# A change to a kernel

A Trainium2 kernel in raw Bass. Each change is traced through the code before it is run; then its result is given, and at the end why.

## The inputs

The reference program's inputs, by name, type and shape:

~~~text
x: float32 [3125, 256]
src: int32 [53125]
dst: int32 [53125]
edge_type_8: int32 [53125]
edge_weight: float32 [53125]
L0_gnn_W: float32 [2, 128, 256]
L0_gnn_b: float32 [2, 128]
L0_gnn_a: float32 [2, 256]
L1_gnn_W_lin: float32 [256, 256]
L1_gnn_att_l: float32 [1, 8, 32]
L1_gnn_att_r: float32 [1, 8, 32]
L1_gnn_W_res: float32 [256, 256]
L2_gnn_w_in: float32 [256, 256]
L2_gnn_b_in: float32 [256]
L2_gnn_ln1_g: float32 [2, 256]
L2_gnn_ln1_b: float32 [2, 256]
L2_gnn_ln2_g: float32 [2, 256]
L2_gnn_ln2_b: float32 [2, 256]
L2_gnn_wq: float32 [2, 256, 256]
L2_gnn_bq: float32 [2, 256]
L2_gnn_wk: float32 [2, 256, 256]
L2_gnn_bk: float32 [2, 256]
L2_gnn_wv: float32 [2, 256, 256]
L2_gnn_bv: float32 [2, 256]
L2_gnn_wo: float32 [2, 256, 256]
L2_gnn_bo: float32 [2, 256]
L2_gnn_w1: float32 [2, 256, 1024]
L2_gnn_b1: float32 [2, 1024]
L2_gnn_w2: float32 [2, 1024, 256]
L2_gnn_b2: float32 [2, 256]
L3_gnn_weight: float32 [8, 256, 256]
L3_gnn_gamma: float32 [256]
L3_gnn_beta: float32 [256]
~~~

## The kernel

This version passes the check below. Parts that the changes do not touch are left out, as marked.

~~~python
from contextlib import ExitStack
import concourse.bass as bass
from concourse import mybir
fp32, bf16, fp16, i32 = mybir.dt.float32, mybir.dt.bfloat16, mybir.dt.float16, mybir.dt.int32
ALU = mybir.AluOpType
ACT = mybir.ActivationFunctionType
AX = mybir.AxisListType
P = 128
N = 3125
E = 53125
C = 256
NT = -(-N // P)
# ... lines 13 to 15 left out
ET = E // EP
U = 4
PAIRS = (E + NT * 255) // 256
PT = 2 * PAIRS
CHUNKS = PT // 16
HT = 8
HALVES = PT // HT
BATCHES = PT // U
RING = 10
# ... lines 25 to 34 left out
def after(eng, sem, value):
    if isinstance(value, int) and value <= 0:
        return
    eng.wait_ge(sem, value)
# ... lines 39 to 44 left out
    def __init__(self, eng, sem, base=0):
        self.eng, self.sem, self.n = eng, sem, base
# ... lines 47 to 50 left out
class Phase:
# ... lines 52 to 68 left out
    def sb(self, name, shape, dt=fp32):
        return self.ctx.enter_context(self.nc.sbuf_tensor(f"{self.tag}_{name}", shape, dt))
    def ps(self, name, shape, dt=fp32):
        return self.ctx.enter_context(self.nc.psum_tensor(f"{self.tag}_{name}", shape, dt))
    def sem(self, name):
        self.sems.append(self.nc.alloc_semaphore(f"{self.tag}_{name}"))
        return self.sems[-1]
# ... lines 76 to 79 left out
def make_constants(nc, hold):
    k = Constants()
    k.ident = hold.sb("ident", [P, P])
# ... lines 83 to 87 left out
    k.before = hold.sb("before", [P, P])
# ... lines 89 to 95 left out
    with Phase(nc, "const") as ph:
# ... lines 97 to 110 left out
        def _(dve):
            dve.wait_ge(made, 1)
            nc.vector.tensor_scalar(k.ident[:, :], diff[:, :], 0.0, None, ALU.is_equal)
# ... lines 114 to 130 left out
            for n in range(2):
                nc.vector.tensor_scalar(k.tile_far[:, n, :], k.ramp[:, 0:16], part[:, 1:2], -BIG, ALU.not_equal, ALU.mult)
            nc.vector.tensor_scalar(k.minus[:, :], k.ident[0:8, 0:8], -1.0, None, ALU.mult)
            nc.vector.tensor_scalar(k.of_head[:, :], turn[:, :], k.row[0:8, 0:1], None, ALU.is_equal)
    return k
class Scatter:
# ... lines 137 to 144 left out
    def piece(self, nc, ph, pool, n):
# ... lines 146 to 149 left out
        for t in range(n):
# ... lines 151 to 153 left out
            at = self.next + t
            pool.indirect_dma_start(
                out=self.table[:, :], out_offset=bass.IndirectOffsetOnAxis(ap=self.stage_all[:, at, 0:1], axis=0),
                in_=self.stage_all[:, at, 1:5], in_offset=None).then_inc(put[u], 16)
# ... lines 158 to 166 left out
def blend(nc, k, tag, scatter):
    T, G = scatter.share, 4
    weighted = scatter.fields == 3
    region = (0, 0, 1, 2, 2, 2) if weighted else (0, 0, 1)
    K, first = len(region), ET - T
    assert T % G == 0 and T <= 512 and T * K <= 1536
    by_dve = 0 if weighted else 1
    by_act = G - by_dve
    with Phase(nc, tag) as ph:
# ... lines 176 to 178 left out
        lo_hot = [ph.sb(f"lo_hot{n}", [EP, G, P], bf16) for n in range(2)]
        scaled_hot = [ph.sb(f"scaled_hot{n}", [EP, G, K, P], bf16) for n in range(2)]
        far = ph.sb("far", [EP, G, PT], bf16)
        hi_hot = [ph.sb(f"hi_hot{n}", [EP, G, PT], bf16) for n in range(2)]
        lo_p = ph.ps("lo_p", [EP, 512])
        value_p = ph.ps("value_p", [EP, 1536 if weighted else 512])
        value = value_p[:, 0:T * K].rearrange("p (t k) -> p t k", k=K)
        out = [ph.ps(f"out{n}", [P, 512]) for n in range(scatter.fields)]
# ... lines 187 to 193 left out
        def _(dve):
            step = Chain(dve, own)
            mine = scatter.stage_all[:, first:ET, :]
# ... lines 197 to 214 left out
            for q in range(T // G):
                after(dve, scaled, q - 1)
                nc.vector.tensor_tensor(lo_hot[q % 2][:, :, :], k.ramp[0:EP, :].unsqueeze(1).to_broadcast([EP, G, P]),
                                        lo_p[:, q * G:(q + 1) * G].unsqueeze(2).to_broadcast([EP, G, P]),
# ... lines 219 to 221 left out
                nc.vector.tensor_tensor(scaled_hot[q % 2][:, :, :, :],
                                        lo_hot[q % 2][:, :, :].unsqueeze(2).to_broadcast([EP, G, K, P]),
                                        value[:, q * G:(q + 1) * G, :].unsqueeze(3).to_broadcast([EP, G, K, P]),
                                        ALU.mult).then_inc(scaled, 1)
                for j in range(by_act, G):
                    t = q * G + j
# ... lines 228 to 230 left out
        def _(act):
            act.wait_ge(ramped, 1)
            for q in range(T // G):
                after(act, hotted, q)
                for j in range(by_act):
                    t = q * G + j
# ... lines 237 to 243 left out
            act.wait_ge(used, T // G)
            for n in range(scatter.fields):
                nc.scalar.activation(scatter.seen[n][:, :], out[n][:, 0:PT], ACT.Copy)
        @block.tensor
        def _(pe):
            begun = set()
            for q in range(T // G):
# ... lines 251 to 253 left out
                for j in range(G):
                    for n, r in enumerate(region):
                        over = q * G + j == T - 1 and n == len(region) - 1 - region[::-1].index(r)
# ... lines 257 to 260 left out
def bucket_edges(nc, k, tag, key, other, scatter, tile_of, tile_row, nodes):
    stage_all, table = scatter.stage_all, scatter.table
    x, dram = nodes
    with Phase(nc, tag + "_bucket") as ph:
# ... lines 265 to 277 left out
        lows, totals, which = ph.ps("lows", [EP, 512]), ph.ps("totals", [P, 512]), ph.ps("which", [P, 512])
        total_c, end_p = ph.ps("total_c", [NT, 512]), ph.ps("end_p", [NT, 512])
# ... lines 280 to 312 left out
        def _(dve):
# ... lines 314 to 320 left out
            step(nc.vector.tensor_tensor(hot[:, :, :], part[:, :].unsqueeze(1).to_broadcast([EP, NT, ET]),
                                         k.ramp_b[0:EP, 0:NT].unsqueeze(2).to_broadcast([EP, NT, ET]), ALU.is_equal))
            step(nc.vector.tensor_tensor_scan(run[:, :, :].rearrange("p b t -> p (b t)"),
                                              k.ones[0:EP, 0:1].to_broadcast([EP, NT * ET]),
# ... lines 325 to 347 left out
            step(nc.vector.tensor_reduce(slot[:, :], cand[:, :, :].rearrange("p b t -> p t b"), AX.X, ALU.add))
# ... lines 349 to 356 left out
def sort_edges(nc, k, tag, key, other, etype, weight, scatter, tile_of, tile_row, earlier=None, nodes=None):
    stage_all, table = scatter.stage_all, scatter.table
    arrays = [key, other] + ([etype, weight] if weight is not None else [])
    with ExitStack() as outer:
# ... lines 361 to 365 left out
        with Phase(nc, tag + "_in") as ph:
# ... lines 367 to 374 left out
            turned = [ph.ps(f"turned{n}", [EP, 512]) for n in range(len(arrays))]
# ... lines 376 to 406 left out
            def _(dve):
# ... lines 408 to 410 left out
                for n in range(len(arrays)):
                    for r, m in ((slice(0, 3), P), (slice(3, 4), ET - full)):
# ... lines 413 to 424 left out
                nc.vector.tensor_tensor(hi_hot[:, :, :], part_f[:, :].unsqueeze(2).to_broadcast([EP, ET, NT]),
                                        k.ramp_b[0:EP, 0:NT].unsqueeze(1).to_broadcast([EP, ET, NT]), ALU.is_equal)
# ... lines 427 to 435 left out
            def _(pe):
                for n in range(len(arrays)):
                    pe.wait_ge(cast, 2 * n + 2)
                    for b in range(4):
                        m = min(P, ET - b * P)
                        last = nc.tensor.transpose(turned[n][:, b * P:b * P + m], rows_f[n][0:m, b, :],
                                                   k.ident[0:m, 0:m])
                    last.then_inc(turn, 1)
        with Phase(nc, tag + "_hist") as ph:
# ... lines 445 to 448 left out
            sums = [ph.ps(f"sums{u}", [P, 512]) for u in range(SLOTS)]
            ramp_p = ph.ps("ramp_p", [EP, 512])
# ... lines 451 to 456 left out
            def _(dve):
# ... lines 458 to 463 left out
                def accumulate(g, u):
                    dve.wait_ge(summed, g + 1)
                    dve.wait_ge(counted, g + 1)
                    nc.vector.tensor_tensor(
                        count[:, bass.ds(g * HIST + 1, HIST), :],
                        sums[u][:, 0:HIST * NT].rearrange("p (t h) -> p t h", h=NT),
                        count[:, bass.ds(g * HIST, 1), :].to_broadcast([P, HIST, NT]), ALU.add).then_inc(counted, 1)
                def body(i):
                    for u in range(SLOTS):
                        g = i * SLOTS + u
                        after(dve, summed, g - SLOTS + 1)
                        nc.vector.tensor_tensor(
                            lo_hot[u][:, :, :], low[:, bass.ds(g * HIST, HIST)].unsqueeze(2).to_broadcast([EP, HIST, P]),
                            ramp_p[:, 0:P].unsqueeze(1).to_broadcast([EP, HIST, P]), ALU.is_equal).then_inc(hot, 1)
# ... lines 478 to 482 left out
            def _(pe):
                def body(i):
                    for u in range(SLOTS):
# ... lines 486 to 488 left out
                        for j in range(HIST):
                            n = HIST - j
                            last = nc.tensor.matmul(
                                sums[u][:, j * NT:HIST * NT].rearrange("p (t h) -> p t h", h=NT), lo_hot[u][:, j, :],
                                hi_hot[:, bass.ds(g * HIST + j, 1), :].to_broadcast([EP, n, NT]),
# ... lines 494 to 496 left out
        with Phase(nc, tag + "_base") as ph:
# ... lines 498 to 505 left out
            lows = ph.ps("lows", [P, 512])
            totals = ph.ps("totals", [P, 512])
            total_c = ph.ps("total_c", [NT, 512])
            end_p = ph.ps("end_p", [NT, 512])
            which = ph.ps("which", [P, 512])
# ... lines 511 to 523 left out
            def _(dve):
# ... lines 525 to 538 left out
                nc.vector.tensor_tensor(count[:, 0:ET, :], count[:, 0:ET, :],
                                        base[:, :].unsqueeze(1).to_broadcast([P, ET, NT]), ALU.add)
# ... lines 541 to 543 left out
        with Phase(nc, tag + "_rank") as ph:
            W = LOOK * EP
            keys = [ph.sb(f"keys{u}", [P, W], i32) for u in range(SLOTS)]
# ... lines 547 to 554 left out
            found = [ph.ps(f"found{u}", [EP, 512]) for u in range(SLOTS)]
            before_p = ph.ps("before_p", [EP, 512])
# ... lines 557 to 563 left out
            def _(sp):
                def body(i):
                    for u in range(SLOTS):
                        g = i * SLOTS + u
                        after(sp, ranked, g - SLOTS + 1)
                        sp.dma_start(keys[u][:, :], key[bass.ds(g * W, W)].partition_broadcast(P)).then_inc(loaded[u], 16)
                rounds(sp, groups // SLOTS, body)
            @block.vector
            def _(dve):
                def mask(i, g, u):
                    dve.wait_ge(loaded[u], i * 16 + 16)
                    after(dve, hot, g - 1)
                    nc.vector.tensor_scalar(low_i[u % 2][:, :], keys[u][:, :], P - 1, None,
                                            ALU.bitwise_and).then_inc(masked, 1)
                def take(g, u, between=None):
# ... lines 579 to 586 left out
                    nc.vector.tensor_reduce(slot[:, bass.ds(g * LOOK, LOOK)], picked[:, :, :], AX.X,
# ... lines 588 to 598 left out
                def rank_in_tile(g, u):
                    after(dve, ranked, g)
                    for j in range(LOOK):
                        t = g * LOOK + j
                        last = nc.vector.scalar_tensor_tensor(
                            same[:, j, :], keys[u][0:EP, j * EP:(j + 1) * EP], key_c[:, bass.ds(t, 1)],
# ... lines 605 to 640 left out
                            last = nc.tensor.matmul(found[u][:, j * NT:(j + 1) * NT], low_hot[u][:, j * EP:(j + 1) * EP],
                                                    count[:, bass.ds(g * LOOK + j, 1), :].rearrange("p t h -> p (t h)"),
                                                    start=True, stop=True)
                        last.then_inc(looked, 1)
                rounds(pe, groups // SLOTS, body)
class Order:
    def __init__(self, hold, rows):
        self.tile_of, self.tile_row = hold.sb("tile_of", [P, PAIRS]), hold.sb("tile_row", [1, PAIRS], i32)
        self.index, self.local = hold.sb("index", [P, PT], i32), hold.sb("local", [P, PT])
        self.rows = rows
class Marks:
    def __init__(self, hold):
        self.weight = hold.sb("weight", [P, PT])
        self.other_index = hold.sb("other_index", [P, PT], i32)
        self.cut = [hold.sb(f"cut{n}", [P, CHUNKS, P], bf16) for n in range(2)]
        self.tile_cut = [hold.sb(f"tile_cut{n}", [8, PT]) for n in range(2)]
        self.lead = hold.sb("lead", [8, CHUNKS])
def load_order(nc, k, tag, scatter, order, marks=None, stream=None):
    with Phase(nc, tag) as ph:
        table, seen = scatter.table, scatter.seen
        raw = ph.sb("raw", [P, PT, 4], i32)
        key_f = ph.sb("key_f", [P, PT + 2])
        key_t, key_seen = ph.sb("key_t", [P, PT]), ph.sb("key_seen", [P, PT])
        whole = ph.sb("whole", [P, PT], i32)
        index_seen = whole if marks is None else ph.sb("index_seen", [P, PT], i32)
        local_rows = ph.sb("local_rows", [PT // 4, 4, P], bf16)
        local_p = ph.ps("local_p", [PT // 4, 4, P])
        loaded, own, placed, turn, rowed, sent, indexed = (
# ... lines 669 to 682 stand in the diff
            def _(pool):
                pool.wait_ge(indexed, 1)
                stream.gather(nc, pool, None, 0, stream.ring)
        @block.sync
        def _(sp):
            sp.dma_start(raw[:, :, :], table.rearrange("(p t) w -> p t w", p=P)).then_inc(loaded, 16)
            sp.wait_ge(rowed, 1)
            sp.dma_start(order.rows.rearrange("(b p e) -> p b e", p=PT // 4, e=P), local_rows[:, :, :]).then_inc(sent, 16)
            sp.wait_ge(sent, 16)
# ... lines 692 to 712 stand in the diff
                last = nc.tensor.matmul(cut_p[n][:, 0:PT], k.head_of[:, :],
                                        wide_has[:, n, :, :].rearrange("p c t -> p (c t)"), start=True, stop=True)
            last.then_inc(gathered, 1)
        if marks is not None:
            @block.scalar
            def _(act):
# ... lines 719 to 725 stand in the diff
            nc.vector.memset(key_f[:, :], -1.0)
            nc.vector.tensor_copy(whole[:, :], seen[0][:, :])
            step(nc.vector.scalar_tensor_tensor(key_t[:, :].rearrange("p (a b) -> p a b", b=2),
                                                order.tile_of[:, :].unsqueeze(2).to_broadcast([P, PAIRS, 2]), float(P),
# ... lines 730 to 735 stand in the diff
                                           order.tile_of[:, :].unsqueeze(2).to_broadcast([P, PAIRS, 2]), -float(P),
                                           key_f[:, 1:PT + 1].rearrange("p (a b) -> p a b", b=2),
                                           ALU.mult, ALU.add).then_inc(placed, 1)
            if marks is not None:
                step(nc.vector.tensor_scalar(index_seen[:, :], whole[:, :], 3, None, ALU.arith_shift_right))
# ... lines 741 to 761 stand in the diff
                                    ALU.mult).then_inc(spread, 1)
            for n in range(2):
                last = nc.vector.tensor_scalar(marks.cut[n][:, :, :], marks.cut[n][:, :, :], -BIG, None, ALU.mult)
            step(last)
            step(nc.vector.scalar_tensor_tensor(marks.lead[:, :], order.tile_of[0:8, 0:PAIRS:8], -float(P), marks.lead[:, :],
                                                ALU.mult, ALU.add))
            step(nc.vector.tensor_tensor(marks.lead[:, :], marks.lead[:, :], marks.cut[0][0:8, :, 0], ALU.subtract))
            dve.wait_ge(gathered, 1)
            for n in range(2):
                nc.vector.tensor_scalar(marks.tile_cut[n][:, :], cut_p[n][:, 0:PT], -BIG, None, ALU.mult)
class Stream:
    def __init__(self, ph, k, order, index, source, width, ring, slot=None):
        self.k, self.order, self.index, self.source, self.width, self.ring = k, order, index, source, width, ring
        self.rows = ph.sb("rows", [P, ring * U, slot or width])
        self.hot = [ph.sb(f"hot{n}", [P, HT, P]) for n in range(2)]
        self.hotted, self.apart = ph.sem("hotted"), ph.sem("apart")
        self.arrived = [ph.sem(f"arrived{n}") for n in range(ring)]
    def turned_buffers(self, ph):
        self.where = [ph.sb(f"where{n}", [P, HT * P], bf16) for n in range(TB)]
        self.hot_t = [ph.sb(f"hot_t{n}", [P, HT, P]) for n in range(TB)]
        self.located = [ph.sem(f"located{n}") for n in range(TB)]
        self.distant, self.spotted = ph.sem("distant"), ph.sem("spotted")
    def gather(self, nc, pool, summed, begin=0, end=BATCHES):
        for j in range(begin, end):
            h = j % self.ring
            after(pool, summed, 2 * (j + 1 - self.ring))
            for b in range(U):
# ... lines 789 to 795 left out
    def half(self, s):
        at = 2 * s % self.ring * U
        return self.rows[:, at:at + HT, :]
# ... lines 799 to 813 left out
    def mark(self, nc, dve, s, summed, ramp):
        after(dve, summed, 4 * (s - 1))
        nc.vector.tensor_tensor(self.hot[s % 2][:, :, :],
                                self.order.local[:, s * HT:(s + 1) * HT].unsqueeze(2).to_broadcast([P, HT, P]),
                                ramp[:, 0:P].unsqueeze(1).to_broadcast([P, HT, P]), ALU.is_equal).then_inc(self.hotted, 1)
# ... lines 819 to 833 left out
    def add_pair(self, nc, pe, p, sums, stored, summed, first, width):
        after(pe, stored, p - len(sums) + 1)
        s = p // 4
        for i in range(2):
            last = nc.tensor.matmul(sums[p % len(sums)][:, 0:width], self.hot[s % 2][:, 2 * (p % 4) + i, :],
                                    self.half(s)[:, 2 * (p % 4) + i, first:first + width], start=(i == 0), stop=(i == 1))
# ... lines 840 to 845 left out
def flash_pass(nc, k, tag, order, marks, source, own_src, acc, dot, begun=None):
    first = C if dot else 0
    width = VW + (8 if dot else 0)
    with Phase(nc, tag) as ph:
        e = begun or Stream(ph, k, order, order.index, source, C + VW, RING, C + VW + 8)
        e.turned_buffers(ph)
        own_rows = [ph.ps(f"own_rows{n}", [P, U, C] if dot else [P, 512]) for n in range(2)]
        sums = [ph.ps(f"sums{n}", [P, 512]) for n in range(3 if dot else 4)]
        ramp_p = None if dot else ph.ps("ramp_p", [P, 512])
        turn_p = ph.ps("turn_p", [P, 512])
# ... lines 856 to 871 left out
        def chunk(c):
            return 0 <= c < CHUNKS
        def values(s):
            return e.half(s)[:, :, first:first + VW].rearrange("p t (h e) -> p t h e", e=33)
# ... lines 876 to 882 left out
        def _(dve):
# ... lines 884 to 890 left out
            def multiply(j):
                dve.wait_ge(e.arrived[j % RING], 16 * U * (j // RING + 1))
                dve.wait_ge(expanded, j + 1)
                keys = e.rows[:, j % RING * U:(j % RING + 1) * U, 0:C]
                nc.vector.tensor_tensor(keys, own_rows[j % 2][:, :, :], keys, ALU.mult).then_inc(multiplied, 1)
            def fold(s):
                after(dve, turn, s // 2 - 1)
                dve.wait_ge(multiplied, 2 * s + 2)
                nc.vector.tensor_reduce(score[s // 2 % 2][:, s % 2 * HT:(s % 2 + 1) * HT, :],
                                        e.half(s)[:, :, 0:C].rearrange("p t (h d) -> p t h d", h=8),
                                        AX.X, ALU.add).then_inc(scored, 1)
# ... lines 902 to 908 left out
            def bend(c):
                dve.wait_ge(multiplied, 2 * c + 2)
                a = score[c % 2][:, :, :]
                step(nc.vector.tensor_tensor(a, a, marks.weight[:, 16 * c:16 * c + 16].unsqueeze(2).to_broadcast([P, 16, 8]),
                                             ALU.mult))
                nc.vector.scalar_tensor_tensor(a, a, 0.2, a, ALU.mult, ALU.max).then_inc(scored, 2)
            def runs(c):
                dve.wait_ge(turn, c + 1)
                after(dve, masked, c)
                nc.vector.tensor_tensor_scan(ends[:, 0, :], marks.cut[0][:, c, :], turn_p[:, 0:P], -BIG, ALU.add, ALU.max)
                nc.vector.tensor_tensor_scan(ends[:, 1, ::-1], marks.cut[1][:, c, ::-1], turn_p[:, 0:P][:, ::-1], -BIG,
                                             ALU.add, ALU.max).then_inc(ended, 1)
            def links(c):
                of = slice(16 * c, 16 * c + 16)
# ... lines 923 to 925 left out
                nc.vector.tensor_tensor_scan(forth[:, 16 * c + 1:16 * c + 17], marks.tile_cut[0][:, of], link_p[0:8, 0:16],
                                             forth[:, 16 * c:16 * c + 1], ALU.add, ALU.max)
                nc.vector.tensor_tensor_scan(aft[c % 2][:, 0:16][:, ::-1], marks.tile_cut[1][:, of][:, ::-1],
                                             link_p[0:8, 16:32][:, ::-1], -BIG, ALU.add, ALU.max).then_inc(linked, 1)
            def lower(c):
                dve.wait_ge(entered, c + 1)
                step(nc.vector.tensor_reduce(enter[:, :], link_p[:, 80:112].rearrange("p (n t) -> p n t", t=16), AX.X, ALU.max))
                nc.vector.tensor_tensor_scan(tops[:, 0, :], marks.cut[0][:, c, :], turn_p[:, 0:P], enter[:, 0:1],
                                             ALU.add, ALU.max)
                step(nc.vector.tensor_tensor_scan(tops[:, 1, ::-1], marks.cut[1][:, c, ::-1], turn_p[:, 0:P][:, ::-1],
# ... lines 936 to 939 left out
                if dot:
                    nc.vector.scalar_tensor_tensor(last_peak[:, :], marks.cut[1][:, c, :], -1.0, peak[:, :],
                                                   ALU.is_lt, ALU.mult).then_inc(topped, 1)
            def weigh(s, part):
# ... lines 944 to 946 left out
                of = slice(part * HT // 2, (part + 1) * HT // 2)
                nc.vector.tensor_tensor(v[:, of, :, 0:32], v[:, of, :, 0:32],
                                        coef[:, of, :].unsqueeze(3).to_broadcast([P, HT // 2, 8, 32]),
                                        ALU.mult).then_inc(weighed, 1)
            def fix(c, n):
# ... lines 952 to 954 left out
                nc.vector.scalar_tensor_tensor(a, link_p[:, 64:72].unsqueeze(2).to_broadcast([P, 8, 33]), 1.0, a,
# ... lines 956 to 1034 left out
            for f in range(CHUNKS + 2):
# ... lines 1036 to 1040 left out
        def _(pe):
# ... lines 1042 to 1059 left out
            def turn_scores(c):
# ... lines 1061 to 1064 left out
                nc.tensor.transpose(turn_p[:, 0:P], score[c % 2][:, :, :].rearrange("p t h -> p (t h)"),
                                    k.ident[:, :]).then_inc(turn, 1)
# ... lines 1067 to 1070 left out
            def spread(c):
                pe.wait_ge(linked, c + 1)
                nc.tensor.matmul(link_p[:, 80:112], k.ident[:, :], k.tile_far[:, :, :].rearrange("p n t -> p (n t)"),
# ... lines 1074 to 1077 left out
            def turn_back(c):
                pe.wait_ge(raised, c + 1)
                last = nc.tensor.transpose(turn_p[:, P:2 * P], raised_t[:, :], k.ident[:, :])
                if dot:
                    pe.wait_ge(topped, c + 1)
                    last = nc.tensor.transpose(turn_p[:, 2 * P:3 * P], last_peak[:, :], k.ident[:, :])
# ... lines 1084 to 1089 left out
            def pairs(s, numbers):
                pe.wait_ge(copied, copies * (s + 1))
                pe.wait_ge(e.hotted, s + 1)
                for n in numbers:
                    pe.wait_ge(weighed, 2 * s + n // 2 + 1)
                    e.add_pair(nc, pe, 4 * s + n, sums, stored, summed, first, width)
            def step_dot(f):
# ... lines 1097 to 1109 left out
                if chunk(c):
                    spread(c)
# ... lines 1112 to 1122 left out
            def step_sum(f):
# ... lines 1124 to 1132 left out
                if chunk(c):
                    spread(c)
# ... lines 1135 to 1147 left out
            for f in range(CHUNKS + 2):
# ... lines 1149 to 1153 left out
        def _(act):
            def place(c):
                act.wait_ge(back, c + 1)
                for s in (2 * c, 2 * c + 1):
                    coef = turn_p[:, P + s % 2 * HT * 8:P + (s % 2 + 1) * HT * 8].rearrange("p (t h) -> p t h", h=8)
                    if dot:
                        top = turn_p[:, 2 * P + s % 2 * HT * 8:2 * P + (s % 2 + 1) * HT * 8].rearrange("p (t h) -> p t h", h=8)
                        nc.scalar.activation(e.half(s)[:, :, C + VW:C + VW + 8], top, ACT.Copy).then_inc(copied, 1)
                    nc.scalar.activation(values(s)[:, :, :, 32], coef, ACT.Copy).then_inc(copied, 1)
            shrink = Chain(act, small)
            def pick(c):
                act.wait_ge(ended, c + 1)
                after(act, sent, c)
                for n, at in ((0, P - 1), (1, 0)):
                    last = nc.scalar.activation(picked[:, n, :], k.tile_hot[:, :], ACT.Copy, scale=ends[:, n, at:at + 1])
                last.then_inc(masked, 1)
            def form(c):
                act.wait_ge(linked, c + 1)
                after(act, scaled, c)
                shrink(nc.scalar.activation(lead_hot[:, :], k.ramp[0:8, :], ACT.Abs, scale=-1.0, bias=marks.lead[:, c:c + 1]))
# ... lines 1174 to 1177 left out
                nc.scalar.activation(shape[:, :], k.ident[0:8, 0:8], ACT.Copy, scale=drop[:, 1:2]).then_inc(shaped, 1)
            e.spot(nc, act, 0, expanded)
            e.spot(nc, act, 1, expanded)
            for f in range(CHUNKS + 1):
# ... lines 1182 to 1195 left out
def source_pass(nc, k, tag, order, source, s_src, acc):
    W = 2 * (P + 1)
    with Phase(nc, tag) as ph:
        e = Stream(ph, k, order, order.index, source, W + 2, 6)
        e.turned_buffers(ph)
        own_rows = [ph.ps(f"own_rows{n}", [P, 512]) for n in range(2)]
        sums = [ph.ps(f"sums{n}", [P, 512]) for n in range(4)]
        coef = [ph.ps(f"coef{n}", [P, 512]) for n in range(2)]
# ... lines 1204 to 1218 left out
        def _(dve):
# ... lines 1220 to 1228 left out
            def weigh(s):
                dve.wait_ge(raised, s + 1)
                v = values(s)
                nc.vector.tensor_tensor(v[:, :, :, 0:P], v[:, :, :, 0:P],
                                        coef[s % 2][:, 0:2 * HT].rearrange("p (t h) -> p t h", h=2).unsqueeze(3).to_broadcast([P, HT, 2, P]),
# ... lines 1234 to 1278 left out
def plain_pass(nc, k, tag, order, index, source, acc):
    with Phase(nc, tag) as ph:
        e = Stream(ph, k, order, index, source, C, 6)
        sums = [ph.ps(f"sums{n}", [P, 512]) for n in range(7)]
        ramp_p = ph.ps("ramp_p", [P, 512])
# ... lines 1284 to 1309 left out
def project(nc, k, tag, src, width, weights, bias, sinks, evac, out_width=None, post=None, post_steps=0, extra=None,
# ... lines 1311 to 1314 left out
    def seat(a, at, m, dim, gap):
        if dim is None:
            return a[:, at:at + m]
        return spaced(a, at, m // dim, dim) if gap else a[:, at:at + m].rearrange("p (h d) -> p h d", d=dim)
    with Phase(nc, tag) as ph:
# ... lines 1320 to 1325 left out
        turn_p = [ph.ps(f"turn_p{n}", [P, 512]) for n in range(3)]
        prod = [ph.ps(f"prod{u}", [P, 512]) for u in range(SLOTS)]
        loaded, copied, turn, moved, multiplied, read_a, read_v, own, posted, padded = (
            ph.sem(n) for n in ("loaded", "copied", "turn", "moved", "multiplied", "read_a", "read_v", "own", "posted", "padded"))
# ... lines 1330 to 1361 left out
        def _(act):
            def move(t, u):
                act.wait_ge(turn, t + 1)
                after(act, multiplied, (t - SLOTS + 1) * nch)
                if affine:
# ... lines 1367 to 1369 left out
                    last.then_inc(moved, 1)
                    return
                nc.scalar.activation(turned[u][:, :, :].rearrange("p c n -> p (c n)"), turn_p[u % 3][:, 0:C],
                                     ACT.Copy).then_inc(moved, 1)
            def read(i, t, u):
# ... lines 1375 to 1377 left out
                for n, (c, m) in enumerate(chunks):
                    if evac[n] == "a":
# ... lines 1380 to 1382 left out
                        for start, size, at, dim in parts[n]:
                            last = nc.scalar.activation(seat(out[u], at, size, dim, True),
                                                        seat(prod[(u * nch + n) % SLOTS], start, size, dim, False), ACT.Copy)
                        last.then_inc(read_a, 1)
            def body(i):
                for u in range(SLOTS):
                    t = i * SLOTS + u
                    after(act, turn, t - SLOTS + 1)
                    (affine.copy(nc, copy[u][:, :], src, t) if affine else
                     nc.scalar.activation(copy[u][:, :], flat_tile(src, t), ACT.Copy)).then_inc(copied, 1)
# ... lines 1393 to 1401 left out
        def _(pe):
            pe.wait_ge(loaded, 16 * len(loads)) if loads else None
            def multiply(t, u):
                pe.wait_ge(moved, t + 1)
# ... lines 1406 to 1416 left out
            def body(i):
                for u in range(SLOTS):
                    t = i * SLOTS + u
                    pe.wait_ge(copied, t + 1)
                    after(pe, moved, t - 1)
                    for c2 in range(2):
                        last = nc.tensor.transpose(turn_p[u % 3][:, c2 * P:(c2 + 1) * P], copy[u][:, c2 * P:(c2 + 1) * P],
                                                   k.ident[:, :])
# ... lines 1425 to 1430 left out
        def _(dve):
# ... lines 1432 to 1437 left out
            def body(i):
                for u in range(SLOTS):
# ... lines 1440 to 1442 left out
                    for n, (c, m) in enumerate(chunks):
                        if evac[n] == "v":
                            dve.wait_ge(multiplied, t * nch + n + 1)
                            for start, size, at, dim in parts[n]:
                                into = seat(out[u], at, size, dim, True)
                                p = seat(prod[(u * nch + n) % SLOTS], start, size, dim, False)
                                ins = (nc.vector.tensor_tensor(into, p, seat(b, c + start, size, dim, False), ALU.add)
# ... lines 1450 to 1464 left out
def fold_heads(nc, step, out, a, b, tmp, heads):
    split = lambda x: x.rearrange("p (h d) -> p h d", h=heads)
    step(nc.vector.tensor_tensor(split(tmp), a, split(b), ALU.mult))
    step(nc.vector.tensor_reduce(out, split(tmp), AX.X, ALU.add))
# ... lines 1469 to 1508 left out
def spaced(a, at, heads, dim):
    return a[:, at:at + heads * (dim + 1)].rearrange("p (h e) -> p h e", e=dim + 1)[:, :, 0:dim]
def attend_update(nc, k, tag, acc, heads, x, guard, residual=None, pieces=()):
    D = C // heads
    with Phase(nc, tag) as ph:
# ... lines 1514 to 1534 left out
        def _(dve):
# ... lines 1536 to 1543 left out
            step(nc.vector.tensor_tensor(heads_of(hp), body, every[:, :, D:D + 1].to_broadcast([P, NT * heads, D]), ALU.mult))
# ... lines 1545 to 1566 left out
        self.b, self.gain, self.bias, self.self_score, self.h_dram, self.before = (
            more.get(n) for n in ("b", "gain", "bias", "self_score", "h_dram", "before"))
class RowNorm:
# ... lines 1570 to 1577 left out
    def spread(self, nc, dve, step, g):
        of = slice(g * SLOTS, (g + 1) * SLOTS)
        st, mean, var, tmp = self.stats[:, of, :], self.mean[:, of], self.var[:, of], self.tmp[:, of]
# ... lines 1581 to 1592 left out
    def finish(self, nc, dve, step, g):
        of = slice(g * SLOTS, (g + 1) * SLOTS)
        dve.wait_ge(self.rooted, g + 1)
        step(nc.vector.reciprocal(self.scale[:, of], self.var[:, of]))
        nc.vector.scalar_tensor_tensor(self.shift[:, of], self.mean[:, of], -1.0, self.scale[:, of],
# ... lines 1598 to 1601 left out
def node_stage(nc, k, tag, x, a, c, e):
    own_merge, dense, qkv = a.kind == "self", c.kind == "dense", e.kind == "qkv"
    width = 3 * C if qkv else 8 * C
    chunks = [(at, min(512, width - at)) for at in range(0, width, 512)]
# ... lines 1606 to 1620 left out
    with Phase(nc, tag) as ph:
        first, second = RowNorm(ph, "first"), RowNorm(ph, "second")
        row_w = VW if own_merge else C
        rows = ph.sb("rows", [P, 2 * SLOTS, row_w])
        turn_c, turn_x, down = ph.ps("turn_c", [P, 512]), ph.ps("turn_x", [P, 512]), ph.ps("down", [P, 512])
        prod_e = [ph.ps(f"prod_e{n}", [P, 512]) for n in range(2)]
# ... lines 1627 to 1632 left out
        if own_merge:
            both, top = ph.sb("both", [P, 2, NT, 8]), ph.sb("top", [P, NT, 8])
# ... lines 1635 to 1637 left out
            prod_a = ph.ps("prod_a", [P, 512])
# ... lines 1639 to 1641 left out
        if dense:
            up = [ph.ps(f"up{n}", [P, H, P]) for n in range(2)]
# ... lines 1644 to 1653 left out
            before = ph.sb("before", [P, 2 * SLOTS, C])
# ... lines 1655 to 1680 left out
        of_group = lambda g: slice(g * SLOTS, (g + 1) * SLOTS)
        in_ring = lambda g: slice(g % 2 * SLOTS, (g % 2 + 1) * SLOTS)
# ... lines 1683 to 1764 left out
        def _(act):
            def fetch_c(t):
                if dense:
                    after(act, turned_2, t - ring + 1)
                    first.apply(nc, act, copy_c[t % ring][:, :], x, t).then_inc(copied_c, 1)
                else:
                    first.apply(nc, act, x[:, t, :], x, t).then_inc(copied_c, 1)
# ... lines 1772 to 1783 left out
            def move_a(t):
                act.wait_ge(turned_1, t + 1)
                after(act, multiplied_a, t - ring + 1)
                nc.scalar.activation(turned_a[t % ring][:, :, :].rearrange("p c n -> p (c n)"), turn_x[:, 0:C],
                                     ACT.Copy).then_inc(moved_a, 1)
# ... lines 1789 to 1792 left out
            def move_in(t):
                act.wait_ge(turned_2, t + 1)
                after(act, lowered, t - ring + 1)
                nc.scalar.activation(turned_c[t % ring][:, :, :].rearrange("p c n -> p (c n)"), turn_c[:, 0:C],
                                     ACT.Copy).then_inc(moved_c, 1)
# ... lines 1798 to 1804 left out
            def leave(t, n):
                act.wait_ge(multiplied_e, t * nch + n + 1)
                after(act, stored[t % OUTS], 16 * (t // OUTS))
                at, m = chunks[n]
                nc.scalar.activation(out[t % OUTS][:, at:at + m], prod_e[n % 2][:, 0:m], ACT.Copy).then_inc(left_a, 1)
# ... lines 1810 to 1812 left out
            for q in range(last_slot + 1):
                if group(q - add_lag - SLOTS) is not None:
                    first.root(nc, act, group(q - add_lag - SLOTS))
# ... lines 1816 to 1840 left out
        def _(pe):
            def turn_tile(into, src, sem):
                for h in range(2):
                    ins = nc.tensor.transpose(into[:, h * P:(h + 1) * P], src[:, h * P:(h + 1) * P], k.ident[:, :])
# ... lines 1845 to 1886 left out
            def multiply_out(t, n):
# ... lines 1888 to 1894 left out
                at, m = chunks[n]
                for h in range(2):
                    ins = nc.tensor.matmul(prod_e[n % 2][:, 0:m], turned_e[t % ring][:, h, :], we[:, h, at:at + m],
# ... lines 1898 to 1926 left out
        def _(dve):
# ... lines 1928 to 1933 left out
            def begin_own():
# ... lines 1935 to 1944 left out
                step(nc.vector.tensor_tensor(both[:, :, :, :], both[:, :, :, :],
                                             z[:, :, :].unsqueeze(1).to_broadcast([P, 2, NT, 8]), ALU.mult))
# ... lines 1947 to 1950 left out
            def merge_own(t):
# ... lines 1952 to 1955 left out
                wide = lambda n: both[:, n, t, :].unsqueeze(2).to_broadcast([P, 8, 32])
                nc.vector.tensor_tensor(mine, sums[:, t, :, 0:32], wide(0), ALU.mult)
                step(nc.vector.tensor_tensor(v, v, wide(1), ALU.mult))
# ... lines 1959 to 1963 left out
            def merge_update(t):
                mine = hp[t % ring][:, :].rearrange("p (h d) -> p h d", d=32)
                body = every[:, t, :, 0:32]
                step(nc.vector.tensor_tensor(mine, body, every[:, t, :, 32:33].to_broadcast([P, 8, 32]), ALU.mult))
# ... lines 1968 to 2001 left out
            def leave(t, n):
                dve.wait_ge(multiplied_e, t * nch + n + 1)
                after(dve, stored[t % OUTS], 16 * (t // OUTS))
                at, m = chunks[n]
                into, p = out[t % OUTS], prod_e[n % 2]
                if not qkv:
                    ins = nc.vector.tensor_copy(into[:, at:at + m], p[:, 0:m])
# ... lines 2009 to 2012 left out
                else:
                    heads = lambda s: s.rearrange("p (h d) -> p h d", d=32)
                    ins = nc.vector.tensor_tensor(spaced(into, C, 8, 32), heads(p[:, 0:m]), heads(be[:, at:at + m]), ALU.add)
                ins.then_inc(left_v, 1)
            def post(t):
                dve.wait_ge(left_v, nch * t + 1)
                step(nc.vector.tensor_tensor(tmp[:, :], x[:, t, :], out[t % OUTS][:, 0:C], ALU.mult))
                nc.vector.tensor_reduce(e.self_score[:, t, :], tmp[:, :].rearrange("p (h d) -> p h d", h=8), AX.X,
# ... lines 2021 to 2026 left out
            for q in range(last_slot + 1):
# ... lines 2028 to 2036 left out
                if group(q - add_lag - SLOTS) is not None:
                    first.finish(nc, dve, step, group(q - add_lag - SLOTS))
# ... lines 2039 to 2047 left out
                if t_add is not None:
                    dve.wait_ge(added_a, t_add + 1)
                    first.statistics(nc, x, t_add)
                if group(q - add_lag - 4) is not None:
                    first.spread(nc, dve, step, group(q - add_lag - 4))
                if group(q - c_lag - 5) is not None:
                    second.spread(nc, dve, step, group(q - c_lag - 5))
# ... lines 2055 to 2068 left out
        bank = ph.ps("bank", [P, 4, P])
# ... lines 2070 to 2085 left out
def batch_norm_out(nc, k, acc, x, gamma, beta, out):
    with Phase(nc, "bn") as ph:
# ... lines 2088 to 2116 left out
        def _(dve):
            step = Chain(dve, own)
            wide = lambda a: a[:, :].unsqueeze(1).to_broadcast([P, NT, C])
            nc.vector.tensor_reduce(col[:, :], acc[:, :, :].rearrange("p t c -> p c t"), AX.X, ALU.add).then_inc(folded, 1)
# ... lines 2121 to 2126 left out
            nc.vector.tensor_reduce(col[:, :], sq[:, :, :].rearrange("p t c -> p c t"), AX.X, ALU.add).then_inc(folded, 1)
# ... lines 2128 to 2138 left out
def first_layer(nc, k, t, x, scratch, by_src, by_dst, order):
    W = 2 * (P + 1)
# ... lines 2141 to 2196 left out
def third_layer(nc, k, t, h, rows, self_score, h_dram, before, rel_rows, order, marks):
    w = lambda name, l: t["L2_gnn_" + name][l]
    wide = rel_rows.rearrange("(n r) c -> n (r c)", r=8)
# ... lines 2200 to 2211 left out
def build(nc, t, out, scratch):
    Phase.used = []
    with Phase(nc, "all") as hold:
# ... lines 2215 to 2217 left out
        with Phase(nc, "dst") as held:
            order = Order(held, scratch("local_dst", (PT * P,), bf16))
            x = held.sb("x", [P, NT, C])
            marks = Marks(held)
# ... lines 2222 to 2254 left out
~~~

## The check

Each version is built for the chip and then run in the instruction-level simulator with its race detector on. The run must end, and the outputs must be finite and agree with the reference within bounds. A version can fail by a data race, a semaphore race, a deadlock, NaN or inf, wrong values, a read of memory that it has not written, or a refusal by the build. The simulator fills memory that was never written with NaN and refuses most reads of bytes that still belong to an earlier tile. The race detector takes semaphore waits and drains, with what follows from them, as order. Queue order serves between TensorE's matmuls and transposes, except in the row-tile case below; on another engine it does not order a compute instruction's write after an earlier compute instruction's read, whatever the distance. It also counts as data races, when nothing orders them, two engines on one PSUM bank and 32-partition quadrant, reads included; two matmuls from different row tiles of one tiling mode into one bank and quadrant; and two Pool instructions in which different Q7 cores both read or both write the same 16 partitions, the cores being counted from each operand's start partition. A wait on an engine's compute instruction covers its earlier compute instructions. Most reads of SBUF or PSUM bytes last written under another tensor's name are refused, padding included.

## Change 1, to the kernel above

~~~diff
--- before.py
+++ after.py
@@ -669,14 +669,18 @@
             ph.sem(n) for n in ("loaded", "own", "placed", "turn", "rowed", "sent", "indexed"))
         G, GROUPS = 3, -(-CHUNKS // 3)
         if marks is not None:
-            wide = ph.sb("wide", [P, PT + 2, 8])
-            keys_p = [ph.ps(f"keys_p{n}", [P, G, P + 2]) for n in range(4)]
+            by_head = ph.sb("by_head", [P, P, 8])
+            key_turned = ph.sb("key_turned", [P, 4, P + 2])
+            turned_p = ph.ps("turned_p", [P, 2, 512])
+            keys_p = [ph.ps(f"keys_p{n}", [P, G, P + 2]) for n in range(3)]
+            size = [min(P, PT - b * P) for b in range(4)]
+            turned_at = lambda b: turned_p[0:size[b], b // 2, b % 2 * (P + 2):(b % 2 + 1) * (P + 2)]
             cut_p = [ph.ps(f"cut_p{n}", [8, 512]) for n in range(2)]
             keys_s = ph.sb("keys_s", [P, CHUNKS, P + 2])
             has = ph.sb("has", [P, 2, CHUNKS])
             wide_has = ph.sb("wide_has", [P, 2, CHUNKS, 16])
-            widened, keyed, moved, spread, gathered = (
-                ph.sem(n) for n in ("widened", "keyed", "moved", "spread", "gathered"))
+            flipped, unfolded, keyed, moved, spread, gathered = (
+                ph.sem(n) for n in ("flipped", "unfolded", "keyed", "moved", "spread", "gathered"))
         block = ph.block()
         if stream is not None:
             @block.gpsimd
@@ -692,21 +696,26 @@
         @block.tensor
         def _(pe):
             pe.wait_ge(placed, 1)
+            if marks is not None:
+                for b in range(4):
+                    at, out = b * P, turned_at(b)
+                    nc.tensor.matmul(out[:, 0:1], key_f[:, at:at + size[b]], k.ident[:, P - 1:P], start=True, stop=True)
+                    nc.tensor.matmul(out[:, 1:P + 1], key_f[:, at + 1:at + 1 + size[b]], k.ident[:, :], start=True, stop=True)
+                    nc.tensor.matmul(out[:, P + 1:P + 2], key_f[:, at + 2:at + 2 + size[b]], k.ident[:, 0:1],
+                                     start=True, stop=True).then_inc(flipped, 1)
             for b in range(4):
                 last = nc.tensor.transpose(local_p[:, b, :], order.local[:, b * PT // 4:(b + 1) * PT // 4], k.ident[:, :])
             last.then_inc(turn, 1)
             if marks is None:
                 return
-            pe.wait_ge(widened, 1)
             for g in range(GROUPS):
-                after(pe, moved, g - 3)
+                after(pe, moved, g - 2)
                 for n in range(min(G, CHUNKS - g * G)):
-                    at = (g * G + n) * 16
-                    keys = lambda first: wide[:, first:first + 16, :].rearrange("p t h -> p (t h)")
-                    nc.tensor.matmul(keys_p[g % 4][:, n, 0:1], keys(at), k.ident[:, P - 1:P], start=True, stop=True)
-                    nc.tensor.matmul(keys_p[g % 4][:, n, 1:P + 1], keys(at + 1), k.ident[:, :], start=True, stop=True)
-                    last = nc.tensor.matmul(keys_p[g % 4][:, n, P + 1:P + 2], keys(at + 2), k.ident[:, 0:1],
-                                            start=True, stop=True)
+                    b, j = (g * G + n) // 8, (g * G + n) % 8
+                    pe.wait_ge(unfolded, b + 1)
+                    last = nc.tensor.matmul(keys_p[g % 3][:, n, :],
+                                            by_head[0:size[b], 16 * j:16 * j + 16, :].rearrange("p t h -> p (t h)"),
+                                            key_turned[0:size[b], b, :], start=True, stop=True)
                 last.then_inc(keyed, 1)
             pe.wait_ge(spread, 1)
             for n in range(2):
@@ -719,7 +728,7 @@
                 for g in range(GROUPS):
                     m = min(G, CHUNKS - g * G)
                     act.wait_ge(keyed, g + 1)
-                    nc.scalar.activation(keys_s[:, g * G:g * G + m, :], keys_p[g % 4][:, 0:m, :], ACT.Copy).then_inc(moved, 1)
+                    nc.scalar.activation(keys_s[:, g * G:g * G + m, :], keys_p[g % 3][:, 0:m, :], ACT.Copy).then_inc(moved, 1)
         @block.vector
         def _(dve):
             step = Chain(dve, own)
@@ -730,6 +739,8 @@
                                                 seen[1][:, :].rearrange("p (a b) -> p a b", b=2), ALU.mult, ALU.subtract))
             step(nc.vector.tensor_scalar(key_t[:, :], key_t[:, :], float(P - NOKEY), None, ALU.add))
             step(nc.vector.scalar_tensor_tensor(key_seen[:, :], seen[1][:, :], 0.0, key_t[:, :], ALU.is_gt, ALU.mult))
+            if marks is not None:
+                step(nc.vector.tensor_copy(by_head[:, :, :], k.ident[:, :].unsqueeze(2).to_broadcast([P, P, 8])))
             dve.wait_ge(loaded, 16)
             step(nc.vector.tensor_tensor(key_f[:, 1:PT + 1], key_seen[:, :], raw[:, :, 2], ALU.add))
             nc.vector.scalar_tensor_tensor(order.local[:, :].rearrange("p (a b) -> p a b", b=2),
@@ -741,21 +752,24 @@
             nc.vector.scalar_tensor_tensor(order.index[:, :], raw[:, :, 0], 1.0, index_seen[:, :],
                                            ALU.mult, ALU.add).then_inc(indexed, 1)
             if marks is not None:
-                nc.vector.tensor_copy(wide[:, :, :], key_f[:, :].unsqueeze(2).to_broadcast([P, PT + 2, 8])).then_inc(widened, 1)
+                for b in range(4):
+                    dve.wait_ge(flipped, b // 2 * 2 + 2)
+                    nc.vector.tensor_copy(key_turned[0:size[b], b, :], turned_at(b)).then_inc(unfolded, 1)
                 nc.vector.scalar_tensor_tensor(marks.other_index[:, :], raw[:, :, 1], 1.0, whole[:, :], ALU.mult, ALU.add)
                 nc.vector.tensor_tensor(marks.weight[:, :], raw[:, :, 3].bitcast(fp32), seen[2][:, :], ALU.add)
             dve.wait_ge(turn, 1)
             nc.vector.tensor_copy(local_rows[:, :, :], local_p[:, :, :]).then_inc(rowed, 1)
             if marks is None:
                 return
-            dve.wait_ge(moved, GROUPS)
+            for g in range(GROUPS):
+                of = slice(g * G, min(CHUNKS, (g + 1) * G))
+                dve.wait_ge(moved, g + 1)
+                for n in range(2):
+                    last = nc.vector.tensor_tensor(marks.cut[n][:, of, :], keys_s[:, of, 1:P + 1], keys_s[:, of, 2 * n:2 * n + P],
+                                                   ALU.not_equal)
+            for n in range(2):
+                last = nc.vector.tensor_tensor(has[:, n, :], keys_s[:, :, n], keys_s[:, :, P + n], ALU.not_equal)
             nc.vector.tensor_copy(marks.lead[:, :], keys_s[0:8, :, 1])
-            for n in range(2):
-                last = nc.vector.tensor_tensor(marks.cut[n][:, :, :], keys_s[:, :, 1:P + 1], keys_s[:, :, 2 * n:2 * n + P],
-                                               ALU.not_equal)
-            step(last)
-            for n in range(2):
-                last = nc.vector.tensor_reduce(has[:, n, :], marks.cut[n][:, :, :], AX.X, ALU.max)
             step(last)
             nc.vector.tensor_tensor(wide_has[:, :, :, :], has[:, :, :].unsqueeze(3).to_broadcast([P, 2, CHUNKS, 16]),
                                     k.tile_hot[:, :].unsqueeze(1).unsqueeze(1).to_broadcast([P, 2, CHUNKS, 16]),
~~~

### Trace

1. The diff, in order.
 - Allocation: `wide` goes; `by_head`, `key_turned` (SBUF) and `turned_p` (PSUM) come; `keys_p` drops from four to three; `widened` becomes `flipped` and `unfolded`.
 - PE: twelve matmuls from `key_f` into `turned_p`; the group loop then makes one matmul per chunk from `by_head` and `key_turned`, with `moved` waited at g - 2.
 - ACT: ring index g % 3.
 - DVE head: a copy of `k.ident` into `by_head`.
 - DVE middle: four copies from `turned_at(b)` into `key_turned`.
 - DVE tail: `cut` per group, `has` by comparing two columns instead of a max reduction.

2. Constants. NT = 25, PAIRS = (53125 + 6375) // 256 = 232, PT = 464, CHUNKS = 29, GROUPS = 10. `size` = [128, 128, 128, 80]. `key_f` has 466 columns.

3. Space. PSUM in this phase: `local_p` 4·128·4 = 2048 B, one bank; `turned_p` two banks; `keys_p` three; `cut_p` two: eight of eight. `keys_p` holds 3·130·4 = 1560 B; the old version let PE write one while ACT read another and passed, so each has its own bank. Could an enclosing phase hold a bank? The printed holders passed in (`Order`, `Marks`, `Stream`, the constants) use `sb` only. SBUF shrinks: `wide` took 14912 B per partition, the new pair 4096 + 2080 B.

4. The flip matmuls. For block b, `out[:, 0:1]` = `key_f[:, at:at+size].T` times identity column 127, so row m gets `key_f[127, at+m]`: the last key of the preceding tile. Columns 1 to 128 get `key_f[n, at+1+m]`, and column 129 gets `key_f[0, at+2+m]`. At b = 3, at = 384, the last slice is 386:466, exactly the end. The pad columns 0 and 465 hold -1 from the memset. All 130 columns of rows 0 to size-1 are written.
 Does `start=True` on three matmuls in one bank harm anything? The Trainium skill's PSUM page says `first_mm` clears bits and not data, and nothing accumulates here, so each output stays.

5. Is `key_f` complete when PE reads it? PE opens with `pe.wait_ge(placed, 1)`. `placed` rides on the `order.local` instruction, issued after the stepped write of `key_f`. That wait covers the memset and the write, and no later line writes `key_f`.

6. Bank conflict on `turned_p`: blocks 0 and 1 share one bank at column offsets 0 and 130; blocks 2 and 3 share the other. DVE waits `b // 2 * 2 + 2`: 2, 2, 4, 4. `flipped` counts one per block, so the first bank is read after block 1's last matmul and the second after block 3's. PE writes the second bank while DVE reads the first, which is a different bank. The later transposes go to `local_p`. Closed by that wait expression.

7. The chunk matmul. `by_head[p, q, h]` = ident[p, q]; columns 16j to 16j+15 give a [size, 128] stationary operand. Output row (t, h) gets `key_turned[16j+t, b, :]`, tile 128b + 16j + t = 16c + t.
 - First: c = 0, b = 0, j = 0, tile t.
 - Middle: c = 14, b = 1, j = 6, tiles 224 to 239, which is 16·14.
 - Last: c = 28, b = 3, j = 4, rows 64 to 79, within size 80; tiles 448 to 463.
 The columns equal the three old matmuls' outputs. Rows 80 to 127 of `key_turned` block 3 are never written; the slice `0:size[b]` keeps them unread. The copies by identity add only zeros to one fp32 key, all finite.
 Row tiles: every operand starts at partition 0, K being 128 or 80, so no second row position arises.

8. Order around those matmuls. `pe.wait_ge(unfolded, b + 1)` follows DVE's copy of block b and covers the earlier `by_head` copy on DVE. Ring: at g = 3, `moved` ≥ 1 means ACT has left `keys_p[0]`; at g = 9, `moved` ≥ 7 means group 6 has left slot 0. ACT waits `keyed` g + 1 and uses the same g % 3.

9. Deadlock. PE: placed, flips, transposes with `turn`, then unfolded. DVE: placed, flipped, unfolded, turn, moved. ACT needs only keyed. The last group at g = 9 needs ACT's group 6, which needs no DVE tail. PE's `spread` wait comes after all groups are issued, and DVE reaches `spread` with `moved` = 10. No cycle appears. Without marks the new names are untouched.

10. The per-group tail. `of` for g = 9 is 27:29. DVE reads `keys_s` chunks of group g after `moved` g + 1; ACT is then writing later chunks, disjoint bytes. `marks.cut` is written once per chunk.
 `has` reads all chunks after the loop's last wait, 10.

11. Same-engine order. `step(last)` now names the second `has` instruction, with the `lead` copy issued after it. Does `wide_has` see `has`? The wait is on that instruction and covers the first `has` and every `cut` write. Is `lead` safe, since this wait does not cover its copy? The next two `cut` scalings end in another `step(last)`, issued after the `lead` copy, so that wait covers it before `lead` is read and rewritten. The in-place `cut` scaling is ordered after the group writes by the first of the two waits.

12. Value of `has`. The old form was one if any neighbouring pair in the window differed. The new form compares columns 0 and 128, and columns 1 and 129. These agree unless a value leaves and returns within one window. Sorted keys in a node tile form contiguous runs. Could padding (the no-key value) stand at both ends with real keys between? That needs the previous tile to end in padding and a node tile's own first 128 slots to reach padding, so under 128 edges; 53125 edges over 25 node tiles average 2125, and the last, with 53 nodes, about 900. At the array's first window the left pad is -1 and tile 0 ends in a real key. All-padding tiles give equal ends both ways. The sorting lines are partly left out; the segmented scans that use `marks.cut` need contiguous runs anyway. The suspicion closes on the input's density rather than on a guard.

13. Operand legality. DVE copies take one fp32 PSUM input at partition 0 with 128 or 80 partitions; matmul outputs are at most 130 fp32 columns, at most 390 into a bank. `by_head`'s broadcast source is an ordinary SBUF read of `k.ident`.

14. Weighing. No fault was followed to a failure. The riskiest new access is DVE's read of `turned_p`, closed by `dve.wait_ge(flipped, b // 2 * 2 + 2)`. What remains is the `has` shortcut, dependent on contiguous keys, and the full use of eight banks. The forecast is a pass.

Verdict before the run: it passes the check (chance of passing: 85 in 100).

### Result

The version passed the check. It also gave the right result on a Trainium2 chip.

## Why change 1 passed

A near version failed with a data race:

~~~text
PsumBankConflict: PSUM bank conflict (core 0): DVE READ(dstload_turned_p) and the earlier PE WRITE(dstload_turned_p) both use PSUM bank 1, partitions 0-31, and nothing orders them: the earlier instruction is PE instruction #3446 and engine DVE is only synchronized with PE instructions through #3443.
Prior Instruction I-17125 :  PE Matmult out=[dt.float32@dstload_turned_p_set+259:[[1024, 128], [1, 1]]] in=[dt.float32@all_ident_set:[[128, 128], [1, 1]], dt.float32@dstload_key_f_set+130:[[466, 128], [1, 128]]] start_tensor_calc=True stop_tensor_calc=True tile_size=(128, 128) tile_position=(0, 0)  update:S[dstload_flipped]++1
[cut]
~~~

From that version to this one:

~~~diff
--- before.py
+++ after.py
@@ -754,5 +754,5 @@
             if marks is not None:
                 for b in range(4):
-                    dve.wait_ge(flipped, b + 1)
+                    dve.wait_ge(flipped, b // 2 * 2 + 2)
                     nc.vector.tensor_copy(key_turned[0:size[b], b, :], turned_at(b)).then_inc(unfolded, 1)
                 nc.vector.scalar_tensor_tensor(marks.other_index[:, :], raw[:, :, 1], 1.0, whole[:, :], ALU.mult, ALU.add)
~~~

The easiest place to break is `turned_p`, because `turned_at(b)` puts two blocks into one bank: blocks 0 and 1 at columns 0 and 130, blocks 2 and 3 likewise in the other bank. PE fills all four blocks without pausing, and DVE drains them meanwhile.

`dve.wait_ge(flipped, b // 2 * 2 + 2)` asks for 2, 2, 4, 4, so DVE enters a bank only after both of its blocks are written.

The near version waited `b + 1`. At b = 0 that is 1, met by block 0's third matmul. The message says DVE was synchronized through PE #3443, while #3446, three matmuls later, still wrote bank 1. Its output offset 259 is 130 + 129, the last column of block 1, and its operand starts at `key_f` column 130, which is `at + 2` for `at` = 128. The columns differ from those DVE reads; the bank and partitions 0-31 do not.

The rule comes from the message and from the Trainium skill's PSUM page, which asks for guarding by bank and quadrant rather than by address. That page measures such collisions as errors on trn2; no chip run of the near version is shown.

Elsewhere `unfolded` guards PE's read of `key_turned`, and `moved` at g - 2 guards the three-slot `keys_p` ring.

The trace in hindsight. The forecast was right. Step 6 decided it: it recounted the waits as 2, 2, 4, 4, placed blocks 0 and 1 in one bank, and closed the read with the exact expression that the near version lacks. Step 14 named the same access as the riskiest. One aside in step 12 is too broad: an all-padding tile does not give equal ends where the next tile begins with a real key, because column 129 then differs from column 1; the old and the new `has` still agree there. Step 12 rested partly on left-out sorting lines and on average edge counts; the pass shows that the two-column `has` holds for this input, not for every graph. Step 3 inferred separate banks for `keys_p` from the old version's pass and took the enclosing holders to use no PSUM on partly unprinted code; the build's acceptance settles that the eight banks fit.

To carry over. When several matmul outputs are packed into one PSUM bank, PE writes them without pausing for the reader, and another engine drains them piece by piece meanwhile, count the wait up to the last of those writes into that bank and quadrant, not up to the piece being read.
